# A change to a kernel

A Trainium2 kernel in Tile for eight cores. Each change is traced through the code before it is run; then its result is given, and at the end why.

## The inputs

From the reference program:

~~~python
kernel_name = 'mk_adj_resnorm_d4_adj_256_d4dc5c'
~~~

The reference program's inputs, by name, type and shape, before any split over the cores:

~~~text
x: bfloat16 [4096, 256]
adj: bfloat16 [4096, 4096]
L0_gnn_Wqkv: bfloat16 [256, 768]
L0_gnn_bqkv: bfloat16 [768]
L0_gnn_Wout: bfloat16 [256, 256]
L0_gnn_bout: bfloat16 [256]
L0_gnn_graph_bias: bfloat16 [1, 1, 1]
L1_gnn_W: bfloat16 [256, 256]
L1_gnn_a: bfloat16 [512]
L2_gnn_W: bfloat16 [256, 256]
L2_gnn_b: bfloat16 [256]
L3_gnn_W: bfloat16 [256, 256]
~~~

## The kernel

This version passes the check below.

~~~python
from concourse import bass, mybir, masks
BF = mybir.dt.bfloat16
F32 = mybir.dt.float32
I32 = mybir.dt.int32
ALU = mybir.AluOpType
ACTF = mybir.ActivationFunctionType
AX = mybir.AxisListType
EPS = 1e-5
D_LO, D_HI = 1e-25, 1e30
AB_HI = 30.0
T = 4
R = 8
KV = 516
GROUP = [list(range(R))]
def input_shard_spec():
    return {"adj": (("core_a", "core_b", "hbm"), None)}
def kernel(tc, ins, outs):
    nc = tc.nc
    pid = nc.sync.partition_id()
    pidv = nc.vector.partition_id()
    out = outs[0]
    with tc.sbuf_pool(name="keep", bufs=1) as keep, tc.sbuf_pool(name="work", bufs=2) as work:
        ET = mybir.EngineType
        early = tc.manual_schedule(engines={ET.PE, ET.Activation, ET.DVE, ET.Pool, ET.SP})
        early.__enter__()
        nc.scalar.preload_act_table_set("natural_log_exp_and_others")
        xo = keep.tile([128, T, 256], BF, name="xo")
        nc.sync.dma_start(out=xo[:], in_=ins["x"][bass.ds(pid * 512, 512), :].rearrange("(t p) d -> p t d", p=128))
        wqkv = keep.tile([128, 2, 768], BF, name="wqkv")
        bqk = keep.tile([128, 4], BF, name="bqk")
        bvr = keep.tile([1, 256], BF, name="bvr")
        gb = keep.tile([128, 1], BF, name="gb")
        ident = keep.tile([128, 128], BF, name="ident")
        qblk = keep.tile([128, 2, T, 2, 128], BF, name="qblk")
        a12 = keep.tile([128, 2, 2], BF, name="a12")
        a12s = keep.tile([128, 4], BF, name="a12s")
        bias0 = keep.tile([128, 256], BF, name="bias0")
        bias2 = keep.tile([128, 256], BF, name="bias2")
        wout = keep.tile([128, 2, 256], BF, name="wout")
        w1 = keep.tile([128, 2, 260], BF, name="w1")
        w2n = keep.tile([128, 2, 256], BF, name="w2n")
        w3 = keep.tile([128, 2, 256], BF, name="w3")
        eps = keep.tile([128, 1], F32, name="eps")
        nc.vector.memset(eps[:], EPS)
        onesc = keep.tile([128, 1], BF, name="onesc")
        nc.vector.memset(onesc[:], 1.0)
        onesr = keep.tile([1, 128], BF, name="onesr")
        nc.vector.memset(onesr[:], 1.0)
        bqkf = keep.tile([128, 4], F32, name="bqkf")
        gbf = keep.tile([128, 1], F32, name="gbf")
        adjT = [keep.tile([128, R, 512], BF, name=f"adjT{t}") for t in range(T)]
        kvs_all = keep.tile([128, T, KV], BF, name="kvs")
        kvs = [kvs_all[:, t, :] for t in range(T)]
        kva = [keep.tile([128, R, KV], BF, name=f"kva{t}") for t in range(T)]
        s1 = [keep.tile([128, 259], BF, name=f"s1_{t}") for t in range(T)]
        e1 = [keep.tile([128, R, 260], BF, name=f"e1_{t}") for t in range(T)]
        s2 = [keep.tile([128, 258], BF, name=f"s2_{t}") for t in range(T)]
        s3 = [keep.tile([128, 256], BF, name=f"s3_{t}") for t in range(T)]
        s4 = [keep.tile([128, 256], BF, name=f"s4_{t}") for t in range(T)]
        cb = keep.tile([128, 512], F32, name="cb")
        eb = keep.tile([128, 512], BF, name="eb")
        xb = keep.tile([128, T, 256], F32, name="xb")
        xn = keep.tile([128, T, 256], BF, name="xn")
        x2p = keep.tile([128, T, 256], F32, name="x2p")
        deg = keep.tile([128, T], F32, name="deg")
        dinv = keep.tile([128, T], F32, name="dinv")
        dinv2 = keep.tile([128, T], F32, name="dinv2")
        av = keep.tile([128, T], F32, name="av")
        w2T = keep.tile([128, 2, 256], BF, name="w2T")
        wa1r = keep.tile([128, 2, 2, 128], BF, name="wa1r")
        bad = keep.tile([128, T], F32, name="bad")
        flag = keep.tile([1, 1], I32, name="flag")
        shared = [a[:] for g in (kva, e1) for a in g]
        adjq = ins["adj"].rearrange("(q p) c -> q p c", p=128)
        outv = out[:, :].rearrange("(r t p) f -> t p r f", r=R, p=128)
        def gather(dst, src, cc, k):
            dst = dst[:, :, 0:src.shape[-1]]
            inc = cc.remote_dma_broadcast_einops(dst, src[:], remote_sem=cc.sems[k], repeat="R p f -> S p R f")
            cc.wait_inc(cc.sems[k], inc, acquire=[dst])
        def rsqrt(o, i, bias):
            nc.scalar.activation(o, i, ACTF.Ln, bias=bias)
            nc.scalar.activation(o, o, ACTF.Exp, scale=-0.5)
        def ln_tiles():
            return work.tile([128, 6], F32, name="st"), work.tile([128, 2], F32, name="mv"), work.tile([128, 1], F32, name="rs")
        def layernorm(src_ap, dst):
            st, mv, rs = ln_tiles()
            nc.vector.bn_stats(out=st[:], in_=src_ap)
            nc.vector.bn_aggr(out=mv[:], in_=st[:])
            rsqrt(rs[:], mv[:, 1:2], eps[:])
            nc.vector.tensor_scalar(out=dst, in0=src_ap, scalar1=mv[:, 0:1], scalar2=rs[:], op0=ALU.subtract, op1=ALU.mult)
        def transposed_stages(psum, src_bf):
            tp = psum.tile([128, 2, 128], BF, name="xtp", tag="ep", bufs=1)
            for k in range(2):
                nc.tensor.transpose(tp[:, k, :], src_bf[:, k * 128:(k + 1) * 128], ident[:])
            yield
            xt = work.tile([128, 2, 128], BF, name="xt")
            nc.scalar.copy(xt[:], tp[:])
            return xt
        def transposed(psum, src_bf, tag="ep"):
            tp = psum.tile([128, 2, 128], BF, name="xtp", tag=tag, bufs=2 if tag == "tp" else 1)
            for k in range(2):
                nc.tensor.transpose(tp[:, k, :], src_bf[:, k * 128:(k + 1) * 128], ident[:])
            xt = work.tile([128, 2, 128], BF, name="xt")
            nc.scalar.copy(xt[:], tp[:])
            return xt
        def accumulators(psa):
            return [psa.tile([128, 512], F32, name="accs", tag=f"accs{q}", bufs=1) for q in range(T)]
        def l0_head(acc, t, slow):
            a4 = acc[:, 0:260].rearrange("p (h c) -> p h c", h=4)
            den = work.tile([128, 4], F32, name="den")
            nc.vector.tensor_copy(den[:], a4[:, :, 64])
            rc = work.tile([128, 4], F32, name="rc")
            nc.vector.reciprocal(rc[:], den[:])
            o = work.tile([128, 4, 64], BF, name="o")
            nc.vector.tensor_tensor(out=o[:], in0=a4[:, :, 0:64], in1=rc[:].unsqueeze(2).to_broadcast([128, 4, 64]), op=ALU.mult)
            if not slow:
                nc.vector.tensor_copy(deg[:, t:t + 1], acc[:, 260:261])
            return den, o
        def l0_epilogue(ps, den, o, t, slow, cc):
            ot = yield from transposed_stages(ps, o[:].rearrange("p h c -> p (h c)"))
            yield
            py = ps.tile([128, 256], F32, name="py", tag="ep", bufs=1)
            for k in range(2):
                nc.tensor.matmul(py[:], lhsT=ot[:, k, :], rhs=wout[:, k, :], start=(k == 0), stop=(k == 1))
            yield
            y = work.tile([128, 256], F32, name="y")
            nc.vector.tensor_tensor(out=y[:], in0=py[:], in1=xb[:, t, :], op=ALU.add)
            st, mv, rs = ln_tiles()
            nc.vector.bn_stats(out=st[:], in_=y[:])
            nc.vector.bn_aggr(out=mv[:], in_=st[:])
            yield
            yield
            rsqrt(rs[:], mv[:, 1:2], eps[:])
            yield
            nc.vector.tensor_scalar(out=xn[:, t, :], in0=y[:], scalar1=mv[:, 0:1], scalar2=rs[:], op0=ALU.subtract, op1=ALU.mult)
            yield
            x1T = yield from transposed_stages(ps, xn[:, t, :])
            yield
            pw = ps.tile([128, 258], F32, name="pw", tag="ep", bufs=1)
            for k in range(2):
                nc.tensor.matmul(pw[:], lhsT=x1T[:, k, :], rhs=w1[:, k, 0:258], start=(k == 0), stop=False, skip_group_check=True)
            for k in range(2):
                nc.tensor.matmul(pw[:, 256:258], lhsT=x1T[:, k, :], rhs=w1[:, k, 258:260], start=False, stop=(k == 1), skip_group_check=True)
            yield
            if slow:
                nc.vector.tensor_copy(av[:, t:t + 1], pw[:, 256:257])
                nc.vector.tensor_copy(s1[t][:, 0:256], pw[:, 0:256])
                nc.vector.memset(s1[t][:, 256:257], 1.0)
            else:
                B = work.tile([128, 1], F32, name="B")
                nc.scalar.activation(B[:], pw[:, 257:258], ACTF.Exp)
                nc.scalar.copy(s1[t][:, 256:257], B[:])
                nc.vector.tensor_scalar(out=s1[t][:, 0:256], in0=pw[:, 0:256], scalar1=B[:], scalar2=None, op0=ALU.mult)
            nc.vector.tensor_copy(s1[t][:, 257:258], pw[:, 257:258])
            nc.vector.tensor_tensor(out=s1[t][:, 258:259], in0=pw[:, 257:258], in1=s1[t][:, 257:258], op=ALU.subtract)
            gather(e1[t], s1[t], cc, 4 + t)
            if not slow:
                ok = work.tile([128, 6], F32, name="ok")
                nc.vector.tensor_copy(ok[:, 4:6], pw[:, 256:258])
                yield
                pb = ps.tile([128, 128], F32, name="pb", tag="ep", bufs=1)
                for k in range(2):
                    for x in range(2):
                        nc.tensor.matmul(pb[:], lhsT=wa1r[:, k, x, :], rhs=x1T[:, k, :], start=(k == 0 and x == 0), stop=(k == 1 and x == 1))
                yield
                c = slice(t * 128, (t + 1) * 128)
                nc.scalar.activation(eb[:, c], pb[:], ACTF.Exp, scale=-0.8)
                nc.vector.tensor_scalar(out=cb[:, c], in0=pb[:], scalar1=-0.8, scalar2=None, op0=ALU.mult)
                yield
                nc.gpsimd.tensor_tensor(out=ok[:, 4:6], in0=ok[:, 4:6], in1=ok[:, 4:6], op=ALU.mult)
                nc.gpsimd.tensor_scalar(out=ok[:, 4:6], in0=ok[:, 4:6], scalar1=AB_HI * AB_HI, scalar2=None, op0=ALU.is_lt)
                hi = work.tile([128, 4], F32, name="hi")
                nc.gpsimd.tensor_scalar(out=hi[:], in0=den[:], scalar1=D_HI, scalar2=None, op0=ALU.is_lt)
                nc.gpsimd.tensor_scalar(out=ok[:, 0:4], in0=den[:], scalar1=D_LO, scalar2=None, op0=ALU.is_gt)
                nc.gpsimd.tensor_tensor(out=ok[:, 0:4], in0=ok[:, 0:4], in1=hi[:], op=ALU.mult)
                nc.gpsimd.tensor_tensor(out=ok[:, 0:2], in0=ok[:, 0:2], in1=ok[:, 2:4], op=ALU.mult)
                nc.gpsimd.tensor_tensor(out=ok[:, 0:2], in0=ok[:, 0:2], in1=ok[:, 4:6], op=ALU.mult)
                nc.gpsimd.tensor_tensor(out=ok[:, 0:1], in0=ok[:, 0:1], in1=ok[:, 1:2], op=ALU.mult)
                nc.gpsimd.tensor_scalar(out=bad[:, t:t + 1], in0=ok[:, 0:1], scalar1=-1.0, scalar2=1.0, op0=ALU.mult, op1=ALU.add)
            yield
        def l1_epilogue(ps, acc, t, cc):
            rc = work.tile([128, 1], F32, name="rc1")
            nc.vector.reciprocal(rc[:], acc[:, 256:257])
            y = work.tile([128, 256], F32, name="y")
            nc.vector.scalar_tensor_tensor(out=y[:], in0=acc[:, 0:256], scalar=rc[:], in1=xn[:, t, :], op0=ALU.mult, op1=ALU.add)
            st, mv, rs = ln_tiles()
            nc.vector.bn_stats(out=st[:], in_=y[:])
            nc.vector.bn_aggr(out=mv[:], in_=st[:])
            yield
            rsqrt(rs[:], mv[:, 1:2], eps[:])
            yield
            nc.vector.tensor_scalar(out=xn[:, t, :], in0=y[:], scalar1=mv[:, 0:1], scalar2=rs[:], op0=ALU.subtract, op1=ALU.mult)
            yield
            x2T = transposed(ps, xn[:, t, :], "tp")
            yield
            pz = ps.tile([128, 256], F32, name="pz", tag=("acc", "ep")[t % 2], bufs=1)
            for k in range(2):
                nc.tensor.matmul(pz[:], lhsT=x2T[:, k, :], rhs=w2T[:, k, :], start=(k == 0), stop=(k == 1))
            yield
            nc.vector.tensor_scalar(out=s2[t][:, 0:256], in0=pz[:], scalar1=dinv2[:, t:t + 1], scalar2=None, op0=ALU.mult)
            nc.gpsimd.tensor_copy(s2[t][:, 256:258], bad[:, t:t + 1].to_broadcast([128, 2]))
            gather(kva[t], s2[t], cc, 8 + t)
            nc.gpsimd.tensor_tensor(out=x2p[:, t, :], in0=xn[:, t, :], in1=bias2[:], op=ALU.add)
            yield
        def l2_epilogue(ps, acc, t, cc):
            y = work.tile([128, 256], F32, name="y")
            nc.vector.scalar_tensor_tensor(out=y[:], in0=acc[:, 0:256], scalar=dinv2[:, t:t + 1], in1=x2p[:, t, :], op0=ALU.mult, op1=ALU.add)
            st, mv, rs = ln_tiles()
            nc.vector.bn_stats(out=st[:], in_=y[:])
            nc.vector.bn_aggr(out=mv[:], in_=st[:])
            rsqrt(rs[:], mv[:, 1:2], eps[:])
            nc.vector.tensor_scalar(out=xn[:, t, :], in0=y[:], scalar1=mv[:, 0:1], scalar2=rs[:], op0=ALU.subtract, op1=ALU.mult)
            yield
            yield
            yield
            yield
            x3T = transposed(ps, xn[:, t, :], "tp")
            yield
            yield
            pz = ps.tile([128, 256], F32, name="pz", tag=("acc", "ep")[t % 2], bufs=1)
            for k in range(2):
                nc.tensor.matmul(pz[:], lhsT=x3T[:, k, :], rhs=w3[:, k, :], start=(k == 0), stop=(k == 1))
            nc.vector.tensor_scalar(out=s3[t][:], in0=pz[:], scalar1=dinv[:, t:t + 1], scalar2=None, op0=ALU.mult)
            gather(e1[t], s3[t], cc, 12 + t)
            yield
        def l3_epilogue(ps, acc, t, cc):
            hr = work.tile([128, 256], F32, name="hr")
            nc.scalar.activation(hr[:], acc[:, 0:256], ACTF.Relu, scale=dinv[:, t:t + 1])
            y = work.tile([128, 256], F32, name="y")
            nc.vector.tensor_tensor(out=y[:], in0=hr[:], in1=xn[:, t, :], op=ALU.add)
            layernorm(y[:], s4[t][:])
            gather(kva[t], s4[t], cc, 16 + t)
            nc.sync.dma_start(out=outv[t], in_=kva[t][:, :, 0:256])
            yield
        def propagate(ps, psa, src, epilogue, cc, active, advance, middle=None):
            acc = accumulators(psa)
            def part(t, q, last=False):
                for r in range(R):
                    nc.tensor.matmul(acc[q][:, 0:256], lhsT=adjT[t][:, r, q * 128:(q + 1) * 128], rhs=src[t][:, r, 0:256], start=(t == 0 and r == 0), stop=(t == T - 1 and r == R - 1))
                    if r % 4 == 3:
                        advance()
            for t, q in ((0, 0), (0, 1), (1, 0), (1, 1), (0, 2), (0, 3)):
                part(t, q)
            if middle:
                middle()
            for q in range(T):
                if q >= 2:
                    part(1, q)
                for t in range(2, T):
                    part(t, q)
                active.append(epilogue(ps, acc[q], q, cc))
        def sum_flags(ps):
            pfl = ps.tile([1, R], F32, name="pfl", tag="ep", bufs=1)
            for t in range(T):
                nc.tensor.matmul(pfl[:], lhsT=onesc[:], rhs=kva[t][:, :, 256], start=(t == 0), stop=(t == T - 1))
            fl = work.tile([1, 1], F32, name="fl")
            nc.vector.tensor_reduce(out=fl[:], in_=pfl[:], op=ALU.add, axis=AX.X)
            nc.vector.tensor_copy(flag[:], fl[:])
        def tail_layers(ps, psa, cc, active, advance, middle=None):
            propagate(ps, psa, kva, l2_epilogue, cc, active, advance)
            propagate(ps, psa, e1, l3_epilogue, cc, active, advance, middle)
            while active:
                advance()
        def slow_path():
            with (tc.psum_pool(name="ps", bufs=2) as ps, tc.psum_pool(name="psa", bufs=1) as psa,
                  tc.sbuf_pool(name="slow", bufs=1) as sl,
                  tc.collective(replica_groups=GROUP, shared_outs=shared, sems=20) as cc):
                na = sl.tile([128, R, T, 128], BF, name="na")
                mk = sl.tile([128, R, T, 128], BF, name="mk")
                s = sl.tile([128, T, R, 128], F32, name="s")
                p = sl.tile([128, T, R, 128], BF, name="p")
                ones = sl.tile([128, 128], BF, name="ones")
                nc.vector.memset(ones[:], 1.0)
                def chunks():
                    for t in range(T):
                        for g in (0, 4):
                            yield t, g, s[:, t, g:g + 4, :], na[:, g:g + 4, t, :], mk[:, g:g + 4, t, :]
                def masked(sc, mc, big):
                    pen = sl.tile([128, 4, 128], F32, name="pen", bufs=2)
                    nc.vector.tensor_scalar(out=pen[:], in0=mc, scalar1=big, scalar2=-big, op0=ALU.mult, op1=ALU.add)
                    nc.vector.tensor_tensor(out=sc, in0=sc, in1=mc, op=ALU.mult)
                    nc.vector.tensor_tensor(out=sc, in0=sc, in1=pen[:], op=ALU.add)
                def softmax_sum(acc_ap, rhs):
                    m = sl.tile([128, 1], F32, name="m")
                    flat = s[:].rearrange("p t r c -> p (t r c)")
                    nc.vector.tensor_reduce(out=m[:], in_=flat, op=ALU.max, axis=AX.X)
                    nm = sl.tile([128, 1], F32, name="nm")
                    nc.vector.tensor_scalar(out=nm[:], in0=m[:], scalar1=-1.0, scalar2=None, op0=ALU.mult)
                    for t in range(T):
                        nc.scalar.activation(p[:, t], s[:, t], ACTF.Exp, bias=nm[:])
                    for t in range(T):
                        tp = ps.tile([128, R, 128], BF, name="ptp", tag="tp")
                        for r in range(R):
                            nc.tensor.transpose(tp[:, r, :], p[:, t, r, :], ident[:])
                        pT = sl.tile([128, R, 128], BF, name="pT", bufs=2)
                        nc.vector.tensor_copy(pT[:], tp[:])
                        for r in range(R):
                            nc.tensor.matmul(acc_ap, lhsT=pT[:, r, :], rhs=rhs(t, r), start=(t == 0 and r == 0), stop=(t == T - 1 and r == R - 1), skip_group_check=True)
                def drain(gen):
                    for _ in gen:
                        pass
                for t in range(T):
                    gather(kva[t], kvs[t], cc, t)
                for q in range(T):
                    nc.sync.dma_start(out=na[:].rearrange("p r t c -> p (r t c)"), in_=adjq[q])
                    nc.vector.tensor_scalar(out=mk[:], in0=na[:], scalar1=0.0, scalar2=None, op0=ALU.not_equal)
                    o4 = sl.tile([128, 260], F32, name="o4")
                    for hd in range(4):
                        pr, hh = hd // 2, hd % 2
                        for t, g, sc, nac, mc in chunks():
                            S = psa.tile([128, 4, 128], F32, name="Sq", tag="accs0")
                            for r in range(4):
                                nc.tensor.matmul(S[:, r, :], lhsT=qblk[:, pr, q, hh, :], rhs=kva[t][:, g + r, pr * 128:(pr + 1) * 128], start=True, stop=True, skip_group_check=True)
                            gba = sl.tile([128, 4, 128], F32, name="gba", bufs=2)
                            nc.vector.tensor_scalar(out=gba[:], in0=nac, scalar1=gbf[:], scalar2=None, op0=ALU.mult)
                            nc.vector.scalar_tensor_tensor(out=sc, in0=S[:], scalar=0.125, in1=gba[:], op0=ALU.mult, op1=ALU.add)
                            masked(sc, mc, 1e9)
                        acc = psa.tile([128, 512], F32, name="acch", tag="accs1")
                        softmax_sum(acc[:, 0:65], lambda t, r: kva[t][:, r, 256 + hd * 65:256 + (hd + 1) * 65])
                        nc.vector.tensor_copy(o4[:, hd * 65:(hd + 1) * 65], acc[:, 0:65])
                    den, o = l0_head(o4, q, True)
                    drain(l0_epilogue(ps, den, o, q, True, cc))
                bf = sl.tile([128, T, R, 2], F32, name="bf")
                for t in range(T):
                    nc.vector.tensor_copy(bf[:, t], e1[t][:, :, 257:259])
                for q in range(T):
                    nc.sync.dma_start(out=na[:].rearrange("p r t c -> p (r t c)"), in_=adjq[q])
                    nc.vector.tensor_scalar(out=mk[:], in0=na[:], scalar1=0.0, scalar2=None, op0=ALU.is_gt)
                    own = mk[:, bass.ds(pidv, 1), q, :]
                    nc.vector.tensor_tensor(out=own, in0=own, in1=ident[:].unsqueeze(1), op=ALU.max)
                    for t, g, sc, nac, mc in chunks():
                        S = psa.tile([128, 4, 128], F32, name="bq", tag="accs0")
                        for r in range(4):
                            for x in range(2):
                                dg = sl.tile([128, 128], BF, name="dg", bufs=2)
                                nc.vector.tensor_scalar(out=dg[:], in0=ident[:], scalar1=bf[:, t, g + r, x:x + 1], scalar2=None, op0=ALU.mult)
                                nc.tensor.matmul(S[:, r, :], lhsT=ones[:], rhs=dg[:], start=(x == 0), stop=(x == 1), skip_group_check=True)
                        z = sl.tile([128, 4, 128], F32, name="z", bufs=2)
                        nc.vector.tensor_scalar(out=z[:], in0=S[:], scalar1=av[:, q:q + 1], scalar2=None, op0=ALU.add)
                        nc.vector.scalar_tensor_tensor(out=sc, in0=z[:], scalar=0.2, in1=z[:], op0=ALU.mult, op1=ALU.max)
                        masked(sc, mc, 9e15)
                    acc = psa.tile([128, 512], F32, name="acch", tag="accs1")
                    softmax_sum(acc[:, 0:257], lambda t, r: e1[t][:, r, 0:257])
                    h1 = sl.tile([128, 257], F32, name="h1", tag=f"h1_{q}")
                    nc.vector.tensor_copy(h1[:], acc[:, 0:257])
                    drain(l1_epilogue(ps, h1, q, cc))
                active = []
                def advance():
                    for a in list(active):
                        drain(a)
                        active.remove(a)
                tail_layers(ps, psa, cc, active, advance)
        with tc.psum_pool(name="ps", bufs=2) as ps, tc.collective(replica_groups=GROUP, shared_outs=shared, sems=20) as cc:
            psa_open = tc.psum_pool(name="psa", bufs=1, reuse_waits="tile")
            with tc.sbuf_pool(name="m0p", bufs=1) as m0p:
                m0 = [m0p.tile([128, R, 512], BF, name=f"m0_{t}") for t in range(T)]
                fac = {}
                bbs = {}
                def factors_sum(t):
                    bbs[t] = work.tile([128, R], F32, name="bb", tag=f"bb{t}", bufs=1)
                    nc.vector.tensor_tensor(out=bbs[t][:], in0=e1[t][:, :, 257], in1=e1[t][:, :, 258], op=ALU.add)
                def factors(t):
                    if t not in bbs:
                        factors_sum(t)
                    bb = bbs[t]
                    Ff = work.tile([128, R], F32, name="Ff", tag=f"Ff{t}", bufs=1)
                    nc.scalar.activation(Ff[:], bb[:], ACTF.Exp, scale=-0.8)
                    lf = work.tile([128, R], F32, name="lf", tag=f"lf{t}", bufs=1)
                    nc.vector.tensor_scalar(out=lf[:], in0=bb[:], scalar1=-0.8, scalar2=None, op0=ALU.mult)
                    fac[t] = (Ff, lf)
                with tc.sbuf_pool(name="l0", bufs=1) as l0, tc.psum_pool(name="pss", bufs=2) as pss:
                    anat = [l0.tile([128, R, T, 128], BF, name="anat", tag="anat", bufs=2) for q in range(T)]
                    def load_adj(eng, q):
                        eng.dma_start(out=anat[q][:].rearrange("p r t c -> p (r t c)"), in_=adjq[q])
                    nc.scalar.dma_start(out=wqkv[:], in_=ins["L0_gnn_Wqkv"].rearrange("(k p) n -> p k n", p=128))
                    with nc.allow_non_contiguous_dma(reason="small vectors"):
                        nc.scalar.dma_start(out=bqk[:], in_=ins["L0_gnn_bqkv"][0:512].rearrange("(c p) -> p c", p=128))
                        nc.scalar.dma_start(out=bvr[:], in_=ins["L0_gnn_bqkv"][512:768].rearrange("(o n) -> o n", o=1))
                        nc.scalar.dma_start(out=gb[:], in_=ins["L0_gnn_graph_bias"].rearrange("a b c -> a (b c)").to_broadcast([128, 1]))
                    load_adj(nc.sync, 0)
                    nc.sync.dma_start(out=w1[:, :, 0:256], in_=ins["L1_gnn_W"].rearrange("(k p) n -> p k n", p=128))
                    nc.sync.dma_start(out=w2n[:], in_=ins["L2_gnn_W"].rearrange("(k p) n -> p k n", p=128))
                    with nc.allow_non_contiguous_dma(reason="small vector"):
                        nc.sync.dma_start(out=a12s[:], in_=ins["L1_gnn_a"].rearrange("(c p) -> p c", p=128))
                    masks.make_identity(nc, ident[:])
                    nc.vector.memset(qblk[:], 0.0)
                    nc.vector.memset(kvs_all[:, :, 256:516].rearrange("p t (h c) -> p t h c", h=4)[:, :, :, 64:65], 1.0)
                    wps = ps.tile([128, 512], F32, name="wps", tag="ep", bufs=1)
                    for _ in range(7):
                        nc.tensor.matmul(wps[:], lhsT=qblk[:, 0, 0, 0, :], rhs=qblk[:, 0, 0:2, :, :], start=True, stop=True)
                    xoT = l0.tile([128, 2, 512], BF, name="xoT")
                    for k in range(2):
                        tp = ps.tile([128, 512], BF, name="tp0", tag="tp")
                        for t in range(T):
                            nc.tensor.transpose(tp[:, t * 128:(t + 1) * 128], xo[:, t, k * 128:(k + 1) * 128], ident[:])
                        (nc.vector.tensor_copy if k == 0 else nc.scalar.copy)(xoT[:, k, :], tp[:])
                    nc.vector.tensor_copy(bqkf[:], bqk[:])
                    nc.vector.tensor_copy(gbf[:], gb[:])
                    steps = [(q, t) for q in range(T) for t in range(T)]
                    items = [(q, t, r) for (q, t) in steps for r in range(0, R, 2)]
                    tps, ees, nzs, mms, Ss, pes, pms, accs = {}, {}, {}, {}, {}, {}, {}, {}
                    PE_BIAS = (6,)
                    gbi = l0.tile([128, 2, 128], BF, name="gbi")
                    for i in range(2):
                        nc.vector.tensor_scalar(out=gbi[:, i, :], in0=ident[:], scalar1=gbf[:], scalar2=8.0, op0=ALU.mult, op1=ALU.mult)
                    def b_transpose(n):
                        if n < len(steps):
                            q, t = steps[n]
                            tps[n] = ps.tile([128, R, 128], BF, name="tpa", tag="tp")
                            for r in range(R):
                                nc.tensor.transpose(tps[n][:, r, :], anat[q][:, r, t, :], ident[:])
                    def b_copy(n):
                        if n < len(steps):
                            q, t = steps[n]
                            nc.vector.tensor_copy(adjT[t][:, :, q * 128:(q + 1) * 128], tps[n][:])
                    def b_exp(n):
                        if n < len(steps):
                            ees[n] = l0.tile([128, 6, 128], BF, name="ee", bufs=2)
                            nc.scalar.activation(ees[n][:, 0:6, :], tps[n][:, 0:6, :], ACTF.Exp, scale=gbf[:])
                    def b_nonzero(n):
                        if n < len(steps):
                            q, t = steps[n]
                            nzs[n] = l0.tile([128, R, 128], BF, name="nz", bufs=2)
                            nc.vector.tensor_scalar(out=nzs[n][:], in0=adjT[t][:, :, q * 128:(q + 1) * 128], scalar1=0.0, scalar2=None, op0=ALU.not_equal)
                    def b_mask(n):
                        if n < len(steps):
                            mms[n] = l0.tile([128, 6, 128], BF, name="mm", bufs=2)
                            nc.vector.tensor_tensor(out=mms[n][:, 0:6, :], in0=ees.pop(n)[:, 0:6, :], in1=nzs[n][:, 0:6, :], op=ALU.mult)
                    def b_mask1(n):
                        q, t = steps[n]
                        qc = slice(q * 128, (q + 1) * 128)
                        nc.gpsimd.tensor_scalar(out=m0[t][:, :, qc], in0=adjT[t][:, :, qc], scalar1=0.0, scalar2=None, op0=ALU.is_gt)
                    def own_mask1(n):
                        q, t = steps[n]
                        if t == q:
                            own = m0[t][:, bass.ds(pidv, 1), q * 128:(q + 1) * 128]
                            nc.vector.tensor_tensor(out=own, in0=own, in1=ident[:].unsqueeze(1), op=ALU.max)
                    def scores(n):
                        if n < len(items):
                            q, t, r = items[n]
                            Ss[n] = pss.tile([128, 4, 2, 128], F32, name="S", tag="S", bufs=2)
                            if r in PE_BIAS:
                                for i in range(2):
                                    for hh in range(2):
                                        nc.tensor.matmul(Ss[n][:, 2 * hh:2 * hh + 2, i, :], lhsT=anat[q][:, r + i, t, :], rhs=gbi[:], start=(i == 0), stop=False, skip_group_check=True)
                            for i in range(2):
                                for pr in range(2):
                                    for hh in range(2):
                                        pp = slice(hh * 64, hh * 64 + 64)
                                        nc.tensor.matmul(Ss[n][:, 2 * hh + pr, i, :], lhsT=kva[t][pp, r + i, pr * 128:(pr + 1) * 128], rhs=qblk[pp, pr, q, hh, :], start=(r not in PE_BIAS), stop=True, skip_group_check=True)
                    def expo(n):
                        pes[n] = l0.tile([128, 4, 2, 128], BF, name="pe", bufs=3)
                        nc.scalar.activation(pes[n][:], Ss.pop(n)[:], ACTF.Exp, scale=0.125)
                    def mask(n):
                        q, t, r = items[n]
                        pms[n] = l0.tile([128, 4, 2, 128], BF, name="pm", bufs=4)
                        nc.vector.tensor_tensor(out=pms[n][:], in0=pes.pop(n)[:], in1=(nzs if r in PE_BIAS else mms)[n // 4][:, r:r + 2, :].unsqueeze(1).to_broadcast([128, 4, 2, 128]), op=ALU.mult)
                    def values(n):
                        q, t, r = items[n]
                        if t == 0 and r == 0:
                            accs[q] = ps.tile([128, 261], F32, name="acc", tag="acc", bufs=1)
                        acc, pm = accs[q], pms.pop(n)
                        for i in range(2):
                            first, last = (t == 0 and r + i == 0), (t == T - 1 and r + i == R - 1)
                            for hd in range(4):
                                nc.tensor.matmul(acc[:, hd * 65:(hd + 1) * 65], lhsT=pm[:, 2 * (hd % 2) + hd // 2, i, :], rhs=kva[t][:, r + i, 256 + hd * 65:256 + (hd + 1) * 65], start=(first and hd == 0), stop=last, skip_group_check=True)
                            nc.tensor.matmul(acc[:, 260:261], lhsT=adjT[t][:, r + i, q * 128:(q + 1) * 128], rhs=onesc[:], start=False, stop=last, skip_group_check=True)
                    pk0 = pss.tile([128, 2, 128], F32, name="pk0", tag="S", bufs=2)
                    pkr = pss.tile([128, 2, 512], F32, name="pkr", tag="S", bufs=2)
                    def keys(dst, c0, c1):
                        for pr in range(2):
                            for k in range(2):
                                nc.tensor.matmul(dst[:, pr, 0:c1 - c0], lhsT=wqkv[:, k, 256 + pr * 128:256 + (pr + 1) * 128], rhs=xoT[:, k, c0:c1], start=(k == 0), stop=(k == 1), skip_group_check=True)
                    def key_bias(src, t0, t1):
                        for pr in range(2):
                            nc.vector.tensor_scalar(out=kvs_all[:, t0:t1, pr * 128:(pr + 1) * 128], in0=src[:, pr, 0:(t1 - t0) * 128].rearrange("p (t c) -> p t c", t=t1 - t0), scalar1=bqkf[:, 2 + pr:3 + pr], scalar2=None, op0=ALU.add)
                    def own_v(t, tag):
                        pv = ps.tile([128, 256], F32, name="pv", tag=tag, bufs=1)
                        for k in range(2):
                            nc.tensor.matmul(pv[:], lhsT=xoT[:, k, t * 128:(t + 1) * 128], rhs=wqkv[:, k, 512:768], start=(k == 0), stop=False)
                        nc.tensor.matmul(pv[:], lhsT=onesr[:], rhs=bvr[:], start=False, stop=True)
                        v4 = kvs[t][:, 256:516].rearrange("p (h c) -> p h c", h=4)
                        nc.scalar.copy(v4[:, :, 0:64], pv[:].rearrange("p (h c) -> p h c", h=4))
                    def own_q(q0, q1):
                        n = (q1 - q0) * 128
                        for pr in range(2):
                            pq = ps.tile([128, q1 - q0, 128], F32, name="pq", tag="acc" if q0 + pr == 0 else "ep", bufs=1)
                            for k in range(2):
                                nc.tensor.matmul(pq[:], lhsT=wqkv[:, k, pr * 128:(pr + 1) * 128], rhs=xoT[:, k, q0 * 128:q1 * 128], start=(k == 0), stop=(k == 1))
                            yield
                            for hh in range(2):
                                pp = slice(hh * 64, hh * 64 + 64)
                                if pr == 0:
                                    nc.vector.tensor_scalar(out=qblk[pp, pr, q0:q1, hh, :], in0=pq[pp, :, :], scalar1=bqkf[pp, pr:pr + 1], scalar2=None, op0=ALU.add)
                                else:
                                    nc.scalar.activation(qblk[pp, pr, q0:q1, hh, :], pq[pp, :, :], ACTF.Identity, bias=bqkf[pp, pr:pr + 1])
                            yield
                    keys(pk0, 0, 128)
                    key_bias(pk0, 0, 1)
                    own_v(0, "ep")
                    gather(kva[0], kvs[0], cc, 0)
                    for _ in own_q(0, 1):
                        pass
                    keys(pkr, 128, 512)
                    key_bias(pkr, 1, 4)
                    for t in range(1, T):
                        own_v(t, ("acc", "ep")[t % 2])
                        gather(kva[t], kvs[t], cc, t)
                    b_transpose(0)
                    b_exp(0)
                    b_copy(0)
                    b_nonzero(0)
                    b_mask(0)
                    scores(0)
                    b_transpose(1)
                    load_adj(nc.gpsimd, 1)
                    with nc.allow_non_contiguous_dma(reason="small vectors"):
                        nc.gpsimd.dma_start(out=bias0[:], in_=ins["L0_gnn_bout"].rearrange("(o n) -> o n", o=1).to_broadcast([128, 256]))
                        nc.gpsimd.dma_start(out=bias2[:], in_=ins["L2_gnn_b"].rearrange("(o n) -> o n", o=1).to_broadcast([128, 256]))
                    nc.gpsimd.dma_start(out=wout[:], in_=ins["L0_gnn_Wout"].rearrange("(k p) n -> p k n", p=128))
                    nc.gpsimd.dma_start(out=w3[:], in_=ins["L3_gnn_W"].rearrange("(k p) n -> p k n", p=128))
                    def later_weights():
                        yield from own_q(1, T)
                        for t in range(T):
                            nc.gpsimd.tensor_tensor(out=xb[:, t, :], in0=xo[:, t, :], in1=bias0[:], op=ALU.add)
                        nc.vector.tensor_copy(a12[:], a12s[:].rearrange("p (s k) -> p k s", s=2))
                        w1T = l0.tile([128, 2, 256], BF, name="w1T")
                        for (src, dst) in ((w1, w1T), (w2n, w2T)):
                            tp = ps.tile([128, 2, 256], BF, name="tpw", tag="ep", bufs=1)
                            for a in range(2):
                                for b in range(2):
                                    nc.tensor.transpose(tp[:, b, a * 128:(a + 1) * 128], src[:, a, b * 128:(b + 1) * 128], ident[:])
                            yield
                            nc.vector.tensor_copy(dst[:], tp[:])
                            yield
                        for k in range(2):
                            pa = ps.tile([128, 2], F32, name="pa", tag="ep", bufs=1)
                            for c in range(2):
                                nc.tensor.matmul(pa[:], lhsT=w1T[:, c, k * 128:(k + 1) * 128], rhs=a12[:, c, :], start=(c == 0), stop=(c == 1))
                            yield
                            nc.vector.tensor_copy(w1[:, k, 256:258], pa[:])
                            nc.vector.tensor_tensor(out=w1[:, k, 258:260], in0=pa[:], in1=w1[:, k, 256:258], op=ALU.subtract)
                            for x in range(2):
                                nc.vector.tensor_copy(wa1r[:, k, x, :], w1[:, k, 256 + 2 * x:257 + 2 * x].to_broadcast([128, 128]))
                            yield
                    load_adj(nc.sync, 2)
                    load_adj(nc.sync, 3)
                    extra = None
                    def finish_values(m):
                        values(m)
                        q = items[m][0]
                        if m % 16 == 15:
                            return l0_epilogue(ps, *l0_head(accs[q], q, False), q, False, cc)
                    for n, (q, t, r) in enumerate(items):
                        st, i = n // 4, n % 4
                        scores(n + 1)
                        expo(n)
                        fresh = finish_values(n - 2) if n > 1 else None
                        if i == 0:
                            b_copy(st + 1)
                            if st > 3:
                                own_mask1(st - 4)
                        mask(n)
                        if i == 1:
                            b_transpose(st + 2)
                            b_nonzero(st + 1)
                        elif i == 2:
                            b_exp(st + 1)
                        elif i == 3:
                            b_mask(st + 1)
                            b_mask1(st)
                        if n == 55:
                            factors_sum(0)
                            factors_sum(1)
                        if n == 58:
                            factors(0)
                            factors(1)
                        if n == 2:
                            fresh = later_weights()
                        if fresh:
                            extra = fresh
                        elif extra:
                            next(extra, None)
                    finish_values(len(items) - 2)
                    last = finish_values(len(items) - 1)
                def degree_scales():
                    rsqrt(dinv[:], deg[:], 0.0)
                    yield
                    zz = work.tile([128, T], F32, name="zz")
                    nc.vector.tensor_scalar(out=zz[:], in0=deg[:], scalar1=0.0, scalar2=None, op0=ALU.is_equal)
                    dd = work.tile([128, T], F32, name="dd")
                    nc.vector.tensor_tensor(out=dd[:], in0=deg[:], in1=zz[:], op=ALU.add)
                    yield
                    rsqrt(dd[:], dd[:], 0.0)
                    yield
                    yield
                    nc.vector.tensor_scalar(out=zz[:], in0=zz[:], scalar1=-1.0, scalar2=1.0, op0=ALU.mult, op1=ALU.add)
                    nc.vector.tensor_tensor(out=dinv2[:], in0=dd[:], in1=zz[:], op=ALU.mult)
                with tc.sbuf_pool(name="l1", bufs=1, reuse_waits="tile") as l1:
                    psa = psa_open.__enter__()
                    acc = accumulators(psa)
                    def prepare(task):
                        t, r, q0, q1 = task
                        if t not in fac:
                            factors(t)
                        c, n = slice(q0 * 128, q1 * 128), (q1 - q0) * 128
                        pf = l1.tile([128, 2, n], BF, name="pf", tag="pf", bufs=5)
                        for i in range(2):
                            if (r + i) % 3 == 1:
                                rl = l1.tile([128, n], F32, name="rl", tag="rl", bufs=2)
                                nc.scalar.activation(rl[:], cb[:, c], ACTF.Relu, bias=fac[t][1][:, r + i:r + i + 1])
                                nc.scalar.activation(pf[:, i, :], rl[:], ACTF.Exp)
                            elif r + i == 6:
                                nc.gpsimd.tensor_scalar(out=pf[:, i, :], in0=eb[:, c], scalar1=fac[t][0][:, r + i:r + i + 1], scalar2=1.0, op0=ALU.mult, op1=ALU.max)
                        return pf
                    def products(t, r2, q0, q1, pm):
                        for r in (r2, r2 + 1):
                            for q in range(q0, q1):
                                nc.tensor.matmul(acc[q][:, 0:257], lhsT=pm[:, r - r2, (q - q0) * 128:(q - q0 + 1) * 128], rhs=e1[t][:, r, 0:257], start=(t == 0 and r == 0), stop=(t == T - 1 and r == R - 1))
                    active = [last]
                    def staged(gen, delay):
                        for _ in range(delay):
                            yield
                        yield from gen
                    def advance():
                        for g in list(active):
                            try:
                                next(g)
                            except StopIteration:
                                active.remove(g)
                    pairs = range(0, R, 2)
                    tasks = [(0, r, 0, 3) for r in pairs] + [(1, r, 0, 3) for r in (0, 2)]
                    late = len(tasks)
                    tasks += [(0, r, 3, 4) for r in pairs] + [(1, r, 3, 4) for r in (0, 2)] + [(1, r, 0, 4) for r in (4, 6)]
                    tasks += [(t, r, 0, 2) for t in (2, 3) for r in pairs]
                    half = len(tasks)
                    tasks += [(t, r, 2, 4) for t in (2, 3) for r in pairs]
                    pfs, masked = {}, []
                    def apply_mask(t, r, q0, q1, pf):
                        c = slice(q0 * 128, q1 * 128)
                        pm = l1.tile([128, 2, (q1 - q0) * 128], BF, name="pm1", tag="pm1", bufs=4)
                        nc.vector.tensor_tensor(out=pm[:], in0=pf[:], in1=m0[t][:, r:r + 2, c], op=ALU.mult)
                        return t, r, q0, q1, pm
                    for k, task in enumerate(tasks):
                        if k == late:
                            while active:
                                advance()
                            active.append(degree_scales())
                            own_mask1(len(steps) - 1)
                        for a in range(k, min(k + 3, len(tasks) if k >= late else late)):
                            if a not in pfs:
                                pfs[a] = prepare(tasks[a])
                        t, r, q0, q1 = task
                        c, n, pf = slice(q0 * 128, q1 * 128), (q1 - q0) * 128, pfs.pop(k)
                        pfs[k] = None
                        for i in range(2):
                            if (r + i) % 3 != 1 and r + i != 6:
                                nc.vector.tensor_scalar(out=pf[:, i, :], in0=eb[:, c], scalar1=fac[t][0][:, r + i:r + i + 1], scalar2=1.0, op0=ALU.mult, op1=ALU.max)
                                advance()
                        if k:
                            masked.append(apply_mask(*unmasked))
                            advance()
                        if len(masked) > 1:
                            products(*masked.pop(0))
                        unmasked = (t, r, q0, q1, pf)
                        if k == half + 1:
                            active += [staged(l1_epilogue(ps, acc[0], 0, cc), 2), staged(l1_epilogue(ps, acc[1], 1, cc), 4)]
                    masked.append(apply_mask(*unmasked))
                    while masked:
                        products(*masked.pop(0))
                    active += [l1_epilogue(ps, acc[2], 2, cc), l1_epilogue(ps, acc[3], 3, cc)]
            tail_layers(ps, psa, cc, active, advance, lambda: sum_flags(ps))
            psa_open.__exit__(None, None, None)
            early.__exit__(None, None, None)
        need = nc.values_load(flag[0:1, 0:1], min_val=0, max_val=4096)
        with tc.If(need > 0):
            slow_path()
~~~

## The check

Each version is built for the chip and then run in the instruction-level simulator with its race detector on. The run must end, and the outputs must be finite and agree with the reference within bounds. A version can fail by a data race, a semaphore race, a deadlock, NaN or inf, wrong values, a read of memory that it has not written, or a refusal by the build. The simulator fills memory that was never written with NaN and refuses most reads of bytes that still belong to an earlier tile. Tile gives a tile its slot at its first write; tiles of one tag take their slots in the order in which the code first writes them, while other ready work may be reordered; a deadlock over slots is found when the kernel is built.

## Change 1, to the kernel above

~~~diff
--- before.py
+++ after.py
@@ -108,13 +108,13 @@
         def l0_head(acc, t, slow):
             a4 = acc[:, 0:260].rearrange("p (h c) -> p h c", h=4)
             den = work.tile([128, 4], F32, name="den")
+            rc = work.tile([128, 4], F32, name="rc")
+            nc.vector.reciprocal(rc[:], a4[:, :, 64])
             nc.vector.tensor_copy(den[:], a4[:, :, 64])
-            rc = work.tile([128, 4], F32, name="rc")
-            nc.vector.reciprocal(rc[:], den[:])
+            if not slow:
+                nc.vector.tensor_copy(deg[:, t:t + 1], acc[:, 260:261])
             o = work.tile([128, 4, 64], BF, name="o")
             nc.vector.tensor_tensor(out=o[:], in0=a4[:, :, 0:64], in1=rc[:].unsqueeze(2).to_broadcast([128, 4, 64]), op=ALU.mult)
-            if not slow:
-                nc.vector.tensor_copy(deg[:, t:t + 1], acc[:, 260:261])
             return den, o
         def l0_epilogue(ps, den, o, t, slow, cc):
             ot = yield from transposed_stages(ps, o[:].rearrange("p h c -> p (h c)"))
@@ -125,47 +125,50 @@
             yield
             y = work.tile([128, 256], F32, name="y")
             nc.vector.tensor_tensor(out=y[:], in0=py[:], in1=xb[:, t, :], op=ALU.add)
+            yield
             st, mv, rs = ln_tiles()
             nc.vector.bn_stats(out=st[:], in_=y[:])
+            yield
             nc.vector.bn_aggr(out=mv[:], in_=st[:])
             yield
-            yield
-            rsqrt(rs[:], mv[:, 1:2], eps[:])
+            nc.scalar.activation(rs[:], mv[:, 1:2], ACTF.Ln, bias=eps[:])
+            yield
+            nc.scalar.activation(rs[:], rs[:], ACTF.Exp, scale=-0.5)
             yield
             nc.vector.tensor_scalar(out=xn[:, t, :], in0=y[:], scalar1=mv[:, 0:1], scalar2=rs[:], op0=ALU.subtract, op1=ALU.mult)
             yield
+            yield
             x1T = yield from transposed_stages(ps, xn[:, t, :])
             yield
-            pw = ps.tile([128, 258], F32, name="pw", tag="ep", bufs=1)
+            pw = ps.tile([128, 386], F32, name="pw", tag="ep", bufs=1)
             for k in range(2):
-                nc.tensor.matmul(pw[:], lhsT=x1T[:, k, :], rhs=w1[:, k, 0:258], start=(k == 0), stop=False, skip_group_check=True)
+                nc.tensor.matmul(pw[:, 0:258], lhsT=x1T[:, k, :], rhs=w1[:, k, 0:258], start=(k == 0), stop=False, skip_group_check=True)
             for k in range(2):
                 nc.tensor.matmul(pw[:, 256:258], lhsT=x1T[:, k, :], rhs=w1[:, k, 258:260], start=False, stop=(k == 1), skip_group_check=True)
-            yield
+            if not slow:
+                for k in range(2):
+                    for x in range(2):
+                        nc.tensor.matmul(pw[:, 258:386], lhsT=wa1r[:, k, x, :], rhs=x1T[:, k, :], start=False, stop=(k == 1 and x == 1), skip_group_check=True)
+            yield
+            c = slice(t * 128, (t + 1) * 128)
             if slow:
                 nc.vector.tensor_copy(av[:, t:t + 1], pw[:, 256:257])
+                nc.vector.tensor_copy(s1[t][:, 256:257], onesc[:])
+                nc.vector.tensor_copy(s1[t][:, 257:258], pw[:, 257:258])
                 nc.vector.tensor_copy(s1[t][:, 0:256], pw[:, 0:256])
-                nc.vector.memset(s1[t][:, 256:257], 1.0)
             else:
                 B = work.tile([128, 1], F32, name="B")
                 nc.scalar.activation(B[:], pw[:, 257:258], ACTF.Exp)
-                nc.scalar.copy(s1[t][:, 256:257], B[:])
+                nc.scalar.activation(s1[t][:, 256:257], pw[:, 257:258], ACTF.Exp)
+                nc.scalar.activation(eb[:, c], pw[:, 258:386], ACTF.Exp, scale=-0.8)
+                nc.vector.tensor_copy(s1[t][:, 257:258], pw[:, 257:258])
                 nc.vector.tensor_scalar(out=s1[t][:, 0:256], in0=pw[:, 0:256], scalar1=B[:], scalar2=None, op0=ALU.mult)
-            nc.vector.tensor_copy(s1[t][:, 257:258], pw[:, 257:258])
             nc.vector.tensor_tensor(out=s1[t][:, 258:259], in0=pw[:, 257:258], in1=s1[t][:, 257:258], op=ALU.subtract)
             gather(e1[t], s1[t], cc, 4 + t)
             if not slow:
                 ok = work.tile([128, 6], F32, name="ok")
+                nc.vector.tensor_scalar(out=cb[:, c], in0=pw[:, 258:386], scalar1=-0.8, scalar2=None, op0=ALU.mult)
                 nc.vector.tensor_copy(ok[:, 4:6], pw[:, 256:258])
-                yield
-                pb = ps.tile([128, 128], F32, name="pb", tag="ep", bufs=1)
-                for k in range(2):
-                    for x in range(2):
-                        nc.tensor.matmul(pb[:], lhsT=wa1r[:, k, x, :], rhs=x1T[:, k, :], start=(k == 0 and x == 0), stop=(k == 1 and x == 1))
-                yield
-                c = slice(t * 128, (t + 1) * 128)
-                nc.scalar.activation(eb[:, c], pb[:], ACTF.Exp, scale=-0.8)
-                nc.vector.tensor_scalar(out=cb[:, c], in0=pb[:], scalar1=-0.8, scalar2=None, op0=ALU.mult)
                 yield
                 nc.gpsimd.tensor_tensor(out=ok[:, 4:6], in0=ok[:, 4:6], in1=ok[:, 4:6], op=ALU.mult)
                 nc.gpsimd.tensor_scalar(out=ok[:, 4:6], in0=ok[:, 4:6], scalar1=AB_HI * AB_HI, scalar2=None, op0=ALU.is_lt)
@@ -495,6 +498,8 @@
                                 else:
                                     nc.scalar.activation(qblk[pp, pr, q0:q1, hh, :], pq[pp, :, :], ACTF.Identity, bias=bqkf[pp, pr:pr + 1])
                             yield
+                            if pr == 0:
+                                yield
                     keys(pk0, 0, 128)
                     key_bias(pk0, 0, 1)
                     own_v(0, "ep")
@@ -533,6 +538,8 @@
                             yield
                             nc.vector.tensor_copy(dst[:], tp[:])
                             yield
+                            if src is w1:
+                                yield
                         for k in range(2):
                             pa = ps.tile([128, 2], F32, name="pa", tag="ep", bufs=1)
                             for c in range(2):
@@ -542,7 +549,8 @@
                             nc.vector.tensor_tensor(out=w1[:, k, 258:260], in0=pa[:], in1=w1[:, k, 256:258], op=ALU.subtract)
                             for x in range(2):
                                 nc.vector.tensor_copy(wa1r[:, k, x, :], w1[:, k, 256 + 2 * x:257 + 2 * x].to_broadcast([128, 128]))
-                            yield
+                            if k == 0:
+                                yield
                     load_adj(nc.sync, 2)
                     load_adj(nc.sync, 3)
                     extra = None
@@ -578,9 +586,13 @@
                         if n == 2:
                             fresh = later_weights()
                         if fresh:
+                            for _ in extra or ():
+                                pass
                             extra = fresh
                         elif extra:
                             next(extra, None)
+                    for _ in extra:
+                        pass
                     finish_values(len(items) - 2)
                     last = finish_values(len(items) - 1)
                 def degree_scales():
~~~

### Trace

1. The diff, hunk by hunk.
 - `l0_head`: `rc` is now taken from `a4[:, :, 64]`, the `deg` copy moves ahead of `o`; `work` tags den, rc, o.
 - `l0_epilogue`: yields move, and `rsqrt` is split into its Ln and Exp. `pw` grows from 258 to 386 columns and `pb` is dropped. `eb`, `cb` and the s1 columns are written from `pw`; tag "ep".
 - slow branch: the memset of s1 column 256 becomes a copy of `onesc`.
 - `own_q`: one more yield after pr 0.
 - `later_weights`: one more yield after w1's transpose; the yield after k = 1 is gone.
 - main loop: the old `extra` is run to its end when a fresh one appears, and again after the loop.

2. `l0_head`. `nc.vector.reciprocal(rc[:], a4[:, :, 64])` reads fp32 PSUM with step 65, one tensor input, into SBUF; on the slow path `a4` is SBUF. VectorE may read PSUM at element-aligned addresses, so the operand is legal. `den` still gets its copy before `return den, o`, and the Pool checks read it later. `rc` no longer depends on `den`, but both come from the same column with the same values. `deg[:, t:t + 1]` reads column 260 of a 261-column `acc`, as before. Nothing lost here.

3. Does `pw` fit, and is the third group accumulated properly? 386 × 4 = 1544 bytes, under the 2048-byte bank. Tag "ep" already holds `wps` of 512 fp32, one full bank, so the tag does not grow. PE order: `pw[:, 0:258]` with k = 0 has start=True, k = 1 adds; `pw[:, 256:258]` twice adds; then four matmuls into `pw[:, 258:386]`, all start=False. The Trainium skill (PSUM) states that `first_mm` clears the written bits of the whole 2 KiB bank over the written quadrants, and that a matmul without it overwrites where the bit is clear. Output is 128 partitions, so all four quadrants were cleared. Columns 258..385 are touched by nothing between that clear and (k, x) = (0, 0), so that one overwrites and sets the bits, and (0,1), (1,0), (1,1) add. The sum equals the old `pb`. No other start=True falls in the bank while `pw` holds it, since the "ep" slot has one tile. The stale-accumulation suspicion closes on that order.

4. Shapes: lhsT `wa1r[:, k, x, :]` is [128,128], rhs `x1T[:, k, :]` is [128,128], output [128,128]. `x1T` is a bf16 `xt` tile; its last reader is now earlier than before.

5. Who writes `wa1r` and `w1[:, k, 256:260]` before the epilogue? Yields of `later_weights`: `own_q` gives 3 + 2 = 5, w1 gives 3, w2n gives 2, k = 0 gives 2, k = 1 gives 1, in all 13. It is made at n = 2 and advanced at n = 3..16, 14 calls; the 14th runs the k = 1 copies and ends. At n = 17 the added `for _ in extra or ()` would finish it in any case, before the q = 0 epilogue has its first step at n = 18. So the removed last yield leaves no unwritten weight.

6. Does the later `own_q` still meet its reader? pr = 0 copies run at the 2nd call (n = 4); after the extra yield pr = 1 matmuls run at the 4th (n = 6), copies at the 5th (n = 7). `scores(16)`, the first with q = 1, is issued at n = 15. `xb` is written at the 6th call, n = 8; its first reader is after n = 18.

7. Epilogue steps: transposes 1, copy 2, `py` 3, `y` 4, bn_stats 5, bn_aggr 6, Ln 7, Exp 8, `xn` 9, 10, transposes 11, copy 12, `pw` 13, s1 and gather 14, Pool checks 15. Heads come at n = 17, 33, 49.
 - q = 0: calls n = 18..32, gather at n = 31.
 - q = 1: calls n = 34..48, gather at n = 47.
 - q = 2: calls n = 50..63, gather at n = 63; the added loop after the main loop runs step 15, Pool only.
 `factors_sum(0)` and `factors_sum(1)` come at n = 55, after both gathers are issued and their `wait_inc` acquires recorded. No read of `e1` precedes its gather.

8. Can the slots lock up? "ep" tiles of one epilogue are written strictly one after another: xtp, copied; py, read by `y`; xtp; pw. The next generator starts only after the old one is drained, so two epilogues never interleave on "ep". At n = 33 and 49 a new `den` is written before the old generator is drained: tag den has 2 slots. The third `den` (n = 49) needs q = 0's released, whose last reader is issued at n = 32. The fourth, from `last`, needs q = 1's, finished at n = 48. `st`, `mv`, `rs`, `y`, `xt` live inside one generator. No cycle.

9. Engines on the `pw` bank: ScalarE reads columns 257 and 258..385, VectorE reads 257, 0..255, 258..385 and 256..257. Both use one tensor; Tile orders any same-bank pair of two engines within a tensor, so ScalarE and VectorE do not collide. The direction follows code order: the `B` Exp, the s1 Exp and the `eb` Exp first, then VectorE. The `tensor_scalar` with `B` as scalar waits for ScalarE's `B`; ScalarE waits for nothing on VectorE there except earlier work. Closed.

10. Values of s1: column 256 is Exp of the same input, written as bf16; before it was bf16 of `B`, the same rounding. Column 257 precedes 258, which subtracts it. All 259 columns are written before `gather(e1[t], s1[t], ...)`. On the slow path `onesc` holds 1.0 in bf16, and `pw[:, 258:386]` is neither written nor read.

11. `eb` and `cb` for the l1 tasks: the first six tasks use columns 0..383. Those of q = 2 are written at step 14, n = 63, before the loop. Columns 384..511 come from `last`, run out by `while active: advance()` at k = late, and `prepare` is limited to indices below `late` until then. No early read. The Ln/Exp split keeps the order and the yield between them adds no other writer of `rs`.

12. Weighing: no fault stands. The riskiest access is the first start=False matmul into `pw[:, 258:386]`; it is closed by the start=True of the k = 0 matmul into `pw[:, 0:258]` in the same bank and quadrants. Forecast: the version ends with the same values as before. What remains is some schedule effect across cores that the printed lines do not show.

Verdict before the run: it passes the check (chance of passing: 90 in 100).

### Result

The version passed the check.

## Why change 1 passed

A near version read memory that it had not written, or went out of bounds:

~~~text
concourse.bass_interp.WorkerFailure: Worker process crashed during simulation: 1 (exit code 1), 2 (exit code 1), 3 (exit code 1), 4 (exit code 1), 6 (exit code 1), 7 (exit code 1), 8 (exit code 1)
Worker 1 raised RuntimeError: Attempt to read data for sbuf tensor w1_120 (id: 18) accessed memory that's partially uninitialized
(The other workers' errors are in this exception's `raised`, and on stderr.)
~~~

From that version to this one:

~~~diff
--- before.py
+++ after.py
@@ -499,5 +499,6 @@
                                     nc.scalar.activation(qblk[pp, pr, q0:q1, hh, :], pq[pp, :, :], ACTF.Identity, bias=bqkf[pp, pr:pr + 1])
                             yield
-                            yield
+                            if pr == 0:
+                                yield
                     keys(pk0, 0, 128)
                     key_bias(pk0, 0, 1)
@@ -538,5 +539,6 @@
                             nc.vector.tensor_copy(dst[:], tp[:])
                             yield
-                            yield
+                            if src is w1:
+                                yield
                         for k in range(2):
                             pa = ps.tile([128, 2], F32, name="pa", tag="ep", bufs=1)
@@ -585,7 +587,11 @@
                             fresh = later_weights()
                         if fresh:
+                            for _ in extra or ():
+                                pass
                             extra = fresh
                         elif extra:
                             next(extra, None)
+                    for _ in extra:
+                        pass
                     finish_values(len(items) - 2)
                     last = finish_values(len(items) - 1)
~~~

The riskiest place is `later_weights`, a generator moved one step per item, because the q = 0 epilogue reads its last output. It is made at n = 2 and gets 14 calls, n = 3 to 16; at n = 17 a fresh epilogue takes its place.

The near version yields 6 times in `own_q`, 6 in the two transposes and 3 in the `pa` loop: 15. The 14th call stops before the k = 1 `pa`, and `extra = fresh` then dropped the generator. So `w1[:, 1, 256:260]` was never written, and the first read of it is `rhs=w1[:, k, 0:258]` at k = 1, where columns 0 to 255 are loaded and 256 and 257 are not, which fits the message's "w1_120 ... partially uninitialized".

`if pr == 0:` and `if src is w1:` bring the total to 13, so the 14th call runs the generator to its end. `for _ in extra or ():` would finish it in any case before the swap.

The loop `for _ in extra:` has its own work. The new epilogue has 15 yields, while q = 2 gets 14 calls (n = 50 to 63); the Pool checks that write its `bad` column run in that loop.

The rule, from the code: a replaced generator never runs its remaining writes.

The trace in hindsight. The forecast was right. Step 5 decided it: 13 yields against 14 calls, with the drain at n = 17 behind them, both recounted and correct. Step 7 also holds: 15 yields against 14 calls for q = 2, closed by the loop after the main loop. Step 3's account of columns 258 to 385 rests on the zero-region rule of the Trainium skill (PSUM) and stands in the code.

Step 12 ranks the PSUM accumulate as riskiest, while the near version broke at the weights of step 5; step 5 had closed that place. The pass settles step 12's doubt about schedule effects for the simulator; the chip was not run.

To carry over. When yields are added to a generator that a loop advances a fixed number of times and then replaces, count yields against calls and look for a drain before the swap and after the loop.
